# Expert phase of the routed FFN: PE step order at the chunk boundary, sync-engine load/store order, scatter pacing, and PE warm-up matmuls

A Trainium2 kernel in raw Bass, reviewed for correctness before it was run.

## The reference

~~~python
import numpy as np
import jax
import jax.numpy as jnp
def _softmax(x, axis=-1):
    return jax.nn.softmax(x, axis=axis)
def _gelu(x):
    return jax.nn.gelu(x, approximate=True)
def _silu(x):
    return jax.nn.silu(x)
def _sigmoid(x):
    return jax.nn.sigmoid(x)
def _layernorm(x, axis=-1, eps=1e-05):
    m = jnp.mean(x, axis=axis, keepdims=True)
    v = jnp.var(x, axis=axis, keepdims=True)
    return (x - m) / jnp.sqrt(v + eps)
def _scatter_add(tgt, idx, src, axis=0):
    return tgt.at[idx].add(src)
def _segment_sum(src, seg, n):
    return jax.ops.segment_sum(src, seg, n)
kernel_name = 'mk_macaron_d1_jaxref_r8_ffa20f'
def setup_inputs(seed: int=0):
    np.random.seed(seed)
    _w = jnp.asarray
    def _L0_attn_setup():
        import jax, jax.numpy as jnp
        import numpy as np
        B, S, E, H = (2, 256, 128, 16)
        D = E // H
        key = jax.random.key(seed)
        ks = jax.random.split(key, 8)
        hidden_states = jax.random.normal(ks[0], (B, S, E), dtype=jnp.float32)
        Wq = jax.random.normal(ks[1], (E, E), dtype=jnp.float32) * 0.02
        Wk = jax.random.normal(ks[2], (E, E), dtype=jnp.float32) * 0.02
        Wv = jax.random.normal(ks[3], (E, E), dtype=jnp.float32) * 0.02
        bq = jnp.zeros((E,), jnp.float32)
        bk = jnp.zeros((E,), jnp.float32)
        bv = jnp.zeros((E,), jnp.float32)
        eye = jnp.eye(E, dtype=jnp.float32)
        Wfq = eye + jax.random.normal(ks[4], (E, E), dtype=jnp.float32) * 0.02
        Wfk = eye + jax.random.normal(ks[5], (E, E), dtype=jnp.float32) * 0.02
        bfq = jnp.zeros((E,), jnp.float32)
        bfk = jnp.zeros((E,), jnp.float32)
        return dict(hidden_states=hidden_states, Wq=Wq, bq=bq, Wk=Wk, bk=bk, Wv=Wv, bv=bv, Wfq=Wfq, bfq=bfq, Wfk=Wfk, bfk=bfk)
    _L0_attn_in = _L0_attn_setup()
    def _L0_ffn_setup():
        import jax, jax.numpy as jnp
        import numpy as np
        E = 32
        K = 4
        H = 128
        F = 128
        LIMIT = 7.0
        ALPHA = 1.702
        EPS = 1e-05
        def _rmsnorm(x, scale):
            t = x * jax.lax.rsqrt(jnp.mean(x * x, axis=-1, keepdims=True) + EPS)
            return t * scale
        def _swiglu(h):
            glu = jnp.minimum(h[..., ::2], LIMIT)
            lin = jnp.clip(h[..., 1::2], -LIMIT, LIMIT)
            return glu * jax.nn.sigmoid(ALPHA * glu) * (lin + 1.0)
        key = jax.random.key(seed)
        ks = jax.random.split(key, 8)
        B, S = (1, 128)
        x = jax.random.normal(ks[0], (B, S, H), dtype=jnp.float32)
        norm_scale = jnp.ones((H,), dtype=jnp.float32)
        gate_w = jax.random.normal(ks[1], (E, H), dtype=jnp.float32) * 0.02
        gate_b = jnp.zeros((E,), dtype=jnp.float32)
        w1 = jax.random.normal(ks[2], (E, 2 * F, H), dtype=jnp.float32) * 0.02
        b1 = jnp.zeros((E, 2 * F), dtype=jnp.float32)
        w2 = jax.random.normal(ks[3], (E, H, F), dtype=jnp.float32) * 0.02
        b2 = jnp.zeros((E, H), dtype=jnp.float32)
        return {'x': x, 'norm_scale': norm_scale, 'gate_w': gate_w, 'gate_b': gate_b, 'w1': w1, 'b1': b1, 'w2': w2, 'b2': b2}
    _L0_ffn_in = _L0_ffn_setup()
    _d = {'L0_attn_hidden_states': _L0_attn_in['hidden_states'], 'L0_attn_Wq': _L0_attn_in['Wq'], 'L0_attn_bq': _L0_attn_in['bq'], 'L0_attn_Wk': _L0_attn_in['Wk'], 'L0_attn_bk': _L0_attn_in['bk'], 'L0_attn_Wv': _L0_attn_in['Wv'], 'L0_attn_bv': _L0_attn_in['bv'], 'L0_attn_Wfq': _L0_attn_in['Wfq'], 'L0_attn_bfq': _L0_attn_in['bfq'], 'L0_attn_Wfk': _L0_attn_in['Wfk'], 'L0_attn_bfk': _L0_attn_in['bfk'], 'L0_ffn_norm_scale': _L0_ffn_in['norm_scale'], 'L0_ffn_gate_w': _L0_ffn_in['gate_w'], 'L0_ffn_gate_b': _L0_ffn_in['gate_b'], 'L0_ffn_w1': _L0_ffn_in['w1'], 'L0_ffn_b1': _L0_ffn_in['b1'], 'L0_ffn_w2': _L0_ffn_in['w2'], 'L0_ffn_b2': _L0_ffn_in['b2']}
    _x0 = _d['L0_attn_hidden_states']
    _d['L0_attn_hidden_states'] = jax.random.normal(jax.random.fold_in(jax.random.key(seed), 1), (16, 256, 128), dtype=_x0.dtype)
    del _x0
    return _d
def reference(L0_attn_hidden_states, L0_attn_Wq, L0_attn_bq, L0_attn_Wk, L0_attn_bk, L0_attn_Wv, L0_attn_bv, L0_attn_Wfq, L0_attn_bfq, L0_attn_Wfk, L0_attn_bfk, L0_ffn_norm_scale, L0_ffn_gate_w, L0_ffn_gate_b, L0_ffn_w1, L0_ffn_b1, L0_ffn_w2, L0_ffn_b2):
    def _L0_attn_ref(hidden_states, Wq, bq, Wk, bk, Wv, bv, Wfq, bfq, Wfk, bfk):
        import jax, jax.numpy as jnp
        import numpy as np
        B, S, E, H = (2, 256, 128, 16)
        D = E // H
        b, s, e = hidden_states.shape
        d = e // H
        q = jax.nn.softmax((hidden_states @ Wq.T + bq) @ Wfq.T + bfq, axis=-1)
        k = jax.nn.softmax((hidden_states @ Wk.T + bk) @ Wfk.T + bfk, axis=-1)
        v = hidden_states @ Wv.T + bv
        split = lambda t: t.reshape(b, s, H, d).transpose(0, 2, 1, 3)
        q, k, v = (split(q), split(k), split(v))
        scores = jnp.einsum('bhsd,bhtd->bhst', q, k)
        probs = scores / jnp.sum(scores, axis=-1, keepdims=True)
        ctx = jnp.einsum('bhst,bhtd->bhsd', probs, v)
        return ctx.transpose(0, 2, 1, 3).reshape(b, s, e)
    def _L0_ffn_ref(x, norm_scale, gate_w, gate_b, w1, b1, w2, b2):
        import jax, jax.numpy as jnp
        import numpy as np
        E = 32
        K = 4
        H = 128
        F = 128
        LIMIT = 7.0
        ALPHA = 1.702
        EPS = 1e-05
        def _rmsnorm(x, scale):
            t = x * jax.lax.rsqrt(jnp.mean(x * x, axis=-1, keepdims=True) + EPS)
            return t * scale
        def _swiglu(h):
            glu = jnp.minimum(h[..., ::2], LIMIT)
            lin = jnp.clip(h[..., 1::2], -LIMIT, LIMIT)
            return glu * jax.nn.sigmoid(ALPHA * glu) * (lin + 1.0)
        B, S, _ = x.shape
        t = _rmsnorm(x, norm_scale)
        g = t @ gate_w.T + gate_b
        tf = t.reshape(-1, H)
        gf = g.reshape(-1, E)
        T = tf.shape[0]
        vals, idx = jax.lax.top_k(gf, K)
        w = jax.nn.softmax(vals, axis=-1)
        combine = jnp.zeros((T, E), dtype=tf.dtype).at[jnp.arange(T)[:, None], idx].add(w)
        h1 = jnp.einsum('th,efh->tef', tf, w1) + b1
        h = _swiglu(h1)
        hw = h * combine[:, :, None]
        out = jnp.einsum('tef,ehf->th', hw, w2) + combine @ b2
        return x + out.reshape(B, S, H)
    x = L0_attn_hidden_states
    x = x + 0.5 * _L0_ffn_ref(_layernorm(x, axis=-1), L0_ffn_norm_scale, L0_ffn_gate_w, L0_ffn_gate_b, L0_ffn_w1, L0_ffn_b1, L0_ffn_w2, L0_ffn_b2)
    x = x + _L0_attn_ref(_layernorm(x, axis=-1), L0_attn_Wq, L0_attn_bq, L0_attn_Wk, L0_attn_bk, L0_attn_Wv, L0_attn_bv, L0_attn_Wfq, L0_attn_bfq, L0_attn_Wfk, L0_attn_bfk)
    x = x + 0.5 * _L0_ffn_ref(_layernorm(x, axis=-1), L0_ffn_norm_scale, L0_ffn_gate_w, L0_ffn_gate_b, L0_ffn_w1, L0_ffn_b1, L0_ffn_w2, L0_ffn_b2)
    return x
_drawn_inputs = setup_inputs
def setup_inputs(seed=0):
    import zlib
    import numpy as np
    out = dict(_drawn_inputs(seed))
    spreads = {'L0_attn_bq': (0.0, 0.1),
     'L0_attn_bk': (0.0, 0.1),
     'L0_attn_bv': (0.0, 0.1),
     'L0_attn_bfq': (0.0, 0.1),
     'L0_attn_bfk': (0.0, 0.1),
     'L0_ffn_norm_scale': (1.0, 0.2),
     'L0_ffn_gate_b': (0.0, 0.1),
     'L0_ffn_b1': (0.0, 0.1),
     'L0_ffn_b2': (0.0, 0.1)}
    factors = {}
    for name, (base, spread) in spreads.items():
        noise = np.random.default_rng([zlib.crc32(name.encode()), seed]).standard_normal(out[name].shape)
        drawn = base * np.exp(spread * noise) if base else spread * noise
        out[name] = jnp.asarray(drawn.astype(out[name].dtype))
    for name, factor in factors.items():
        out[name] = (out[name] * factor).astype(out[name].dtype)
    return out
~~~

## The kernel before

This version passed the check below.

Parts that the change does not touch are left out, as marked.

~~~python
from contextlib import ExitStack
import concourse.bass as bass
from concourse import mybir
P = 128
H = 128
NTOK = 4096
NTILE = NTOK // P
NCHUNK = 2
CT = NTILE // NCHUNK
NE = 32
TOPK = 4
PAIRS = CT * TOPK
GT = 4
EW = 3 * H
ST = -(-(CT * TOPK + NE - 1) // (2 * GT)) * 2 * GT
NG = ST // GT
GW = GT * H
SLOTS = ST * P
NB = CT // 2
NHEAD = 16
HD = H // NHEAD
EPS = 1e-5
LIMIT = 7.0
NPHASE = 2 * NCHUNK
NRG = CT // GT
CG = 4
NCG = CT // CG
KVW = H + NHEAD
NGF = NCHUNK * NG
SCALAR_TILES = [t for t in range(CT) if t % GT < GT // 2]
VECTOR_TILES = [t for t in range(CT) if t % GT >= GT // 2]
COMB_A = NG + 4
CTA = 10
COMB_B = 2
CTB = 4
STORE_LAG = 5
NIDLE = 18
ALU = mybir.AluOpType
ACT = mybir.ActivationFunctionType
F32 = mybir.dt.float32
BF16 = mybir.dt.bfloat16
I32 = mybir.dt.int32
U32 = mybir.dt.uint32
X_AXIS = mybir.AxisListType.X
def sweep(eng, lead, n, tail, body, cut=None, late=None, steps=2):
    for k in range(lead):
        body(k, k % 2, k // 2)
    for first, stop, run in ((lead, cut or n, body), (cut or n, n, late)):
        if first < stop:
            assert (stop - first) % steps == 0 and first % 2 == 0
            with eng.Fori(0, (stop - first) // steps) as i:
                for j in range(steps):
                    run(i * steps + (first + j), j % 2, i * (steps // 2) + (first + j) // 2)
    for k in range(n, n + tail):
        (late or body)(k, k % 2, k // 2)
def live(k, lag, n):
    return not isinstance(k, int) or 0 <= k - lag < n
def wait_count(eng, sem, count):
    if not isinstance(count, int) or count > 0:
        eng.wait_ge(sem, count)
def build(nc, x, wq, bq, wk, bk, wvT, bv, wfqT, bfq, wfkT, bfk,
          nscale, gwT, gate_b, w12T, b1, b2, out, xs, ys):
    with ExitStack() as ctx:
        def sb(name, shape, dt=F32):
            return ctx.enter_context(nc.sbuf_tensor(name, shape, dt))
        def sem(name):
            return ctx.enter_context(nc.semaphore(name))
        X = sb("X", [P, NTILE * H])
        U = sb("U", [P, NTILE * H])
        W = sb("W", [P, NE * EW])
        YG = sb("YG", [P, PAIRS, H])
        xrow = sb("xrow", [P, 2, GW])
        xT = sb("xT", [P, 2, GW])
        glulin = sb("glulin", [P, 2, 2, GW])
        glu, lin = glulin[:, 0], glulin[:, 1]
        swish = sb("swish", [P, 2, GW])
        hid = sb("hid", [P, 2, GW])
        hidT = sb("hidT", [P, 2, GW])
        yrow = sb("yrow", [P, 2, GW])
        ident = sb("ident", [P, P])
        centre = sb("centre", [P, P])
# ... lines 82 to 156 left out
        PS = ctx.enter_context(nc.psum_tensor("PS", [P, 8, 512], F32))
        TP = [PS[:, 0, :], PS[:, 1, :]]
        H1 = [PS[:, 2:4, :].rearrange("p a n -> p (a n)"), PS[:, 4:6, :].rearrange("p a n -> p (a n)")]
        HT = PS[:, 6, :]
        YP = PS[:, 7, :]
        LOG = [PS[:, 2, 0:GT * NE], PS[:, 5, 0:GT * NE]]
        RANK = PS[:, 3, :]
        CNT = PS[0:NE, 4, 0:1]
        SPAN = PS[0:NE, 4, 2:3]
        BASE = PS[:, 4, 4:4 + NE]
        EID = PS[0:1, 4, 64:64 + ST]
        EXPERT = PS[:, 7, 384:384 + NE]
        WTOP = [PS[:, 5, 256 + c * PAIRS:256 + (c + 1) * PAIRS] for c in range(NCHUNK)]
        KV = PS[:, 6, 0:H + 2]
        CTX = PS[:, 7, 0:2 * KVW].rearrange("p (a n) -> p a n", a=2)
# ... lines 172 to 253 left out
        ZN = 8 * H
        zero = YG[:, 0:8, :].rearrange("p (o a) h -> p o (a h)", o=1)
        ZW = PAIRS // 2 * H
        NZ = SLOTS * H // (P * ZW)
        assert NZ * P * ZW == SLOTS * H
        NROUTER, NB12, NATTN, NW = 3, 3 + TOPK, 7 + 3, 1
        NCONST = 20
        def w1_pair(k):
            return W[:, bass.ds(k * (2 * EW), 2 * EW)].rearrange("p (e n) -> p e n", n=EW)[:, :, 0:2 * H]
        block = ctx.enter_context(nc.Block())
        @block.sync
        def _(sp):
            for g in range(NRG):
                t = slice(g * GT, (g + 1) * GT)
                sp.dma_start(X[:, g * GW:(g + 1) * GW].rearrange("p (t h) -> p t h", h=H), x_v[0][:, t])\
                    .then_inc(x_loaded[g], 16)
            sp.dma_start(scale_col[:], nscale).then_inc(router_loaded, 16)
            sp.dma_start(gw[:], gwT).then_inc(router_loaded, 16)
            sp.dma_start(gb_f[:], gate_b.partition_broadcast(96)).then_inc(router_loaded, 16)
            for r in range(3):
                sp.dma_start(b1_f[NE * r:NE * r + NE, :], b1).then_inc(b_loaded, 16)
            for k in range(TOPK):
                sp.dma_start(b2_s[NE * k:NE * k + NE, :], b2).then_inc(b_loaded, 16)
            sp.wait_ge(zero_ready, 1)
            for c in range(NCHUNK):
                for z in range(NZ):
                    sp.dma_start(xs[c].rearrange("(z p a) h -> z p (a h)", z=NZ, p=P)[z]
                                 .rearrange("p (o n) -> p o n", n=ZN), zero.broadcast_to([P, ZW // ZN, ZN]))\
                        .then_inc(filled[c], 16)
                if c == 0:
                    for d in range(1, NCHUNK):
                        sp.dma_start(X[:, d * CT * H:(d + 1) * CT * H].rearrange("p (t h) -> p t h", h=H),
                                     x_v[d]).then_inc(x_rest_loaded, 16)
                    sp.dma_start(W[:], w12T).then_inc(w_loaded, 16)
                    for dst, src in ((wq_s, wq), (wk_s, wk), (wfq_s, wfqT), (wfk_s, wfkT)):
                        sp.dma_start(dst[:], src).then_inc(attn_loaded, 16)
                    sp.dma_start(qkvW[:, 2 * H:3 * H], wvT).then_inc(attn_loaded, 16)
                    sp.dma_start(bqk_s[:, 0:1], bq).then_inc(attn_loaded, 16)
                    sp.dma_start(bqk_s[:, 1:2], bk).then_inc(attn_loaded, 16)
                    for n, src in enumerate((bfq, bfk, bv)):
                        sp.dma_start(abias_f[:, n * H:(n + 1) * H], src.partition_broadcast(96)).then_inc(attn_loaded, 16)
            sp.wait_ge(bias_ready, 2)
            for q in range(3):
                sp.dma_start(b1_3[q:q + 1, :].rearrange("o (e n) -> o e n", n=2 * H), b1_p[NE * q:NE * q + NE, :])\
                    .then_inc(b1_spread, 16)
            def experts(f):
                def load(c, k, r):
                    t0 = f * (NGF + 3) + c * NG
                    wait_count(sp, turned, k + (t0 - 4 if c == 0 and isinstance(k, int) and k < 2 else t0 - 1))
                    sp.dma_start(xrow[:, r, :], xs_v[c][bass.ds(k, 1)].rearrange("g p n -> (g p) n"))\
                        .then_inc(xrow_loaded[r], 16)
                def store(c, k, r):
                    sp.wait_ge(yrow_ready, k + (f * NGF + c * NG + 1))
                    sp.dma_start(ys_v[c][bass.ds(k, 1)].rearrange("g p n -> (g p) n"), yrow[:, r, :])\
                        .then_inc(yrow_stored[r], 16)
                lead = STORE_LAG + 1
                for c in range(NCHUNK):
                    sp.wait_ge(scattered[c], 16 * PAIRS * (f + 1))
                    for k in range(lead):
                        load(c, k, k % 2)
                        if k >= STORE_LAG:
                            store(c, k - STORE_LAG, (k - STORE_LAG) % 2)
                        elif c:
                            store(c - 1, NG - STORE_LAG + k, (NG - STORE_LAG + k) % 2)
                    with sp.Fori(0, (NG - lead) // 2) as i:
                        for r in range(2):
                            load(c, i * 2 + (lead + r), r)
                            store(c, i * 2 + (lead + r - STORE_LAG), (r + STORE_LAG) % 2)
                for k in range(NG - STORE_LAG, NG):
                    store(NCHUNK - 1, k, k % 2)
            for f in range(2):
                experts(f)
            for c in range(NCHUNK):
                for g in range(NCG):
                    sp.wait_ge(b2_added, NCHUNK + c + 1)
                    done = PAIRS * (NCHUNK + c) + CG * TOPK * (g + 1)
                    sp.wait_ge(combined, done - TOPK if done == PAIRS * NPHASE else done)
                    t = c * CT + g * CG
                    n = CG - 1 if t + CG == NTILE else CG
                    sp.dma_start(out_v[c * NCG + g][:, 0:n], X[:, t * H:(t + n) * H].rearrange("p (t h) -> p t h", h=H))\
                        .then_inc(out_stored, 16)
            sp.wait_ge(combined, PAIRS * NPHASE)
            sp.dma_start(out_v[NTILE // CG - 1][:, CG - 1], X[:, (NTILE - 1) * H:NTILE * H]).then_inc(out_stored, 16)
            sp.wait_ge(out_stored, 16 * (NCHUNK * NCG + 1))
        @block.gpsimd
        def _(pool):
# ... lines 340 to 352 left out
            step(g.memset(headcol[:], 1.0))
            step(g.memset(ones[:], 1.0))
            step(g.iota(expert_no[:], [[1, NE]], base=0, channel_multiplier=0, allow_small_or_imprecise_dtypes=True))
            step(g.iota(slot_no[:], [[1, ST]], base=0, channel_multiplier=0, allow_small_or_imprecise_dtypes=True))
            step(g.iota(steps128[:], [[P, CT]], base=0, channel_multiplier=0, allow_small_or_imprecise_dtypes=True))
            pool.wait_ge(const_step, made[0])
            step(g.affine_select(out=ident[:], in_=ident[:], compare_op=ALU.not_equal, fill=1.0, base=0,
# ... lines 360 to 376 left out
            assert made[0] == NCONST
            pool.wait_ge(const_step, made[0])
            for q in range(NRG):
                ch = chosen[:, q * GT * TOPK * NE:(q + 1) * GT * TOPK * NE].rearrange("p (t k e) -> p t k e", k=TOPK, e=NE)
                two = pairsum[:].rearrange("p (t k e) -> p t k e", k=2, e=NE)
                m = mask[:, q * GT * NE:(q + 1) * GT * NE]
                pool.wait_ge(chosen_ready, q + 1)
                wait_count(pool, mask_ready, q)
                with nc.allow_low_precision(reason="sums of at most one 1, then of at most four"):
                    g.tensor_tensor(two, ch[:, :, 0:2], ch[:, :, 2:4], ALU.add).then_inc(pairs_ready, 1)
                    pool.wait_ge(pairs_ready, q + 1)
                    g.tensor_tensor(m.rearrange("p (t e) -> p t e", e=NE), two[:, :, 0], two[:, :, 1], ALU.add)\
                        .then_inc(mask_ready, 1)
                    if q < NRG - 1:
                        pool.wait_ge(mask_ready, q + 1)
                        wait_count(pool, tsum_ready, q)
                        g.tensor_tensor(halves[:], m[:, 0:2 * NE], m[:, 2 * NE:4 * NE], ALU.add).then_inc(halves_ready, 1)
                        pool.wait_ge(halves_ready, q + 1)
                        g.tensor_tensor(tsum[:, q * NE:(q + 1) * NE], halves[:, 0:NE], halves[:, NE:2 * NE], ALU.add)\
                            .then_inc(tsum_ready, 1)
            def keep_to_experts(f, c, i):
                k, part = divmod((36 * i + (2750 if c else -50)) // 10, 10)
                if k < 1:
                    return
                if part >= 7 and k < NGF:
                    pool.wait_ge(xT_ready, f * NGF + k + 1)
                elif part >= 5 and k >= 3:
                    pool.wait_ge(hidT_ready, f * NGF + k - 2)
                elif part >= 2:
                    pool.wait_ge(turned, f * (NGF + 3) + k + 1)
                elif k > 1:
                    pool.wait_ge(multiplied, f * (NGF + 2) + k - 1)
            def keep_to_front(i):
                if 20 <= i < 32 and (i - 20) % 3 == 0:
                    pool.wait_ge(mask_ready, NRG + (i - 20) // 3 + 1)
                elif i == 31:
                    pool.wait_ge(counted, NCHUNK)
                elif i == 33:
                    pool.wait_ge(based, 2 * NCHUNK)
                elif i == 35:
                    pool.wait_ge(fold_done, 1)
                elif 36 <= i < 36 + NE // 2:
                    pool.wait_ge(w_ready, i - 35)
                elif i == 54:
                    pool.wait_ge(b2_copied, 2)
                elif i == 58:
                    pool.wait_ge(b2_done, 1)
                elif i == 61:
                    pool.wait_ge(b2_added, 1)
            def keep_to_attention(c, i):
                ph = NCHUNK + c
                k, part = divmod((i - 9 - 2 * c) * 355 // 100, 10)
                if 0 <= k <= NB + 1 and part < 4:
                    pool.wait_ge(qkv_turned, c * (NB + 2) + k + 1)
                elif 2 <= k <= NB + 2:
                    pool.wait_ge(ctx_kv_done, c * (NB + 1) + k - 1)
                elif i == 47 or i == 49:
                    pool.wait_ge(logits_done, ph * NRG + (i - 45) // 2)
                elif 53 <= i < 53 + 2 * NRG and i % 2:
                    pool.wait_ge(mask_ready, ph * NRG + (i - 51) // 2)
                elif i == 61:
                    pool.wait_ge(counted, ph + 1)
            def keep_to_b2(i):
# ... lines 440 to 443 left out
            def scatter(ph):
                c = ph % NCHUNK
                pool.wait_ge(u_done, CT // 2 * (ph + 1))
                pool.wait_ge(u2_done, CT // 2 * (ph + 1))
                pool.wait_ge(rows_ready, CT * ph + (GT if ph else 1))
                if ph < NCHUNK:
                    pool.wait_ge(filled[c], 16 * NZ)
                for t in range(CT):
# ... lines 452 to 455 left out
                    for k in range(TOPK):
# ... lines 457 to 463 left out
                        pool.indirect_dma_start(
                            out=xs[c], out_offset=bass.IndirectOffsetOnAxis(ap=row[:, i:i + 1], axis=0),
                            in_=U[:, (c * CT + t) * H:(c * CT + t + 1) * H], in_offset=None,
                        ).then_inc(scattered[c], 16)
            def gather(ph):
                c = ph % NCHUNK
                for r in range(2):
                    pool.wait_ge(yrow_stored[r], 16 * (NG // 2) * (ph + 1))
                if ph == 0:
                    for d in range(NCHUNK):
# ... lines 474 to 496 left out
        def _(act):
# ... lines 498 to 501 left out
            def route(ph, n):
# ... lines 503 to 505 left out
                if ph >= NCHUNK:
                    act.wait_ge(scattered[c], 16 * PAIRS * (ph // NCHUNK))
                def rows(first, stop):
                    for t in SCALAR_TILES[first:stop]:
# ... lines 510 to 515 left out
                for q in range(NRG):
                    Q = ph * NRG + q
                    act.wait_ge(uT_done, Q + 1)
                    wait_count(act, logits_done, Q - 1)
                    a.activation(tT[:, q % 2, :], TP[q % 2], ACT.Copy, scale=scale_col[:, 0:1]).then_inc(tT_done, 1)
                    if q == 0:
                        rows(GT, CT // 2)
# ... lines 523 to 533 left out
            def experts(f):
                g0, t0, m0 = f * NGF, f * (NGF + 3), f * (NGF + 2)
                def step(k, r, m):
                    s = 1 - r
                    if live(k, 4, NGF):
                        act.wait_ge(multiplied, k + (m0 - 1))
                        wait_count(act, yrow_stored[r], (m + (g0 // 2 - 2)) * 16)
                        a.activation(yrow[:, r, :], YP, ACT.Copy).then_inc(yrow_ready, 1)
                    if live(k, 2, NGF):
                        act.wait_ge(glu_ready, k + (g0 - 1))
                        wait_count(act, hid_ready, k + (g0 - 3))
                        a.activation(swish[:, r, :], glu[:, r, :], ACT.Gelu_apprx_sigmoid).then_inc(swish_ready, 1)
                    if live(k, 3, NGF):
                        act.wait_ge(turned, k + (t0 + 1))
                        wait_count(act, multiplied, k + (m0 - 2))
                        a.activation(hidT[:, s, :], HT, ACT.Copy).then_inc(hidT_ready, 1)
                    if live(k, 0, NGF):
                        act.wait_ge(turned, k + (t0 + 1))
                        wait_count(act, multiplied, k + (m0 - 1))
                        a.activation(xT[:, r, :], TP[r], ACT.Copy, bias=1.0).then_inc(xT_ready, 1)
                sweep(act, 8, NGF, 4, step, steps=4)
            def attention(c, n):
# ... lines 556 to 590 left out
            def shifted_w1(k, r, m):
                act.wait_ge(shift_done, k + 1)
                a.activation(w1_pair(k), TP[r].rearrange("p (e n) -> p e n", e=2), ACT.Copy).then_inc(w_ready, 1)
            sweep(act, 0, NE // 2, 0, shifted_w1)
            def add_b2(f):
# ... lines 596 to 608 left out
        def _(dve):
# ... lines 610 to 633 left out
            def route(ph, n, between=None):
# ... lines 635 to 639 left out
                if ph >= NCHUNK:
                    dve.wait_ge(scattered[c], 16 * PAIRS * (ph // NCHUNK))
                for t in VECTOR_TILES:
                    i = (c * CT + t) * H
# ... lines 644 to 652 left out
                for q in range(NRG):
                    Q = ph * NRG + q
# ... lines 655 to 688 left out
                v.tensor_tensor(dlog[:].rearrange("p (t k) -> p t k", k=TOPK), t8[:, :, 0:TOPK],
                                t8[:, :, 0:1].broadcast_to(tk), ALU.subtract).then_inc(dlog_ready, 1)
                dve.wait_ge(counted, ph + 1)
                link(v.tensor_copy(counts[:], CNT))
# ... lines 693 to 759 left out
            def split(src, rest, dst):
# ... lines 761 to 764 left out
                link(v.tensor_tensor(rest[64:96, :], rest[64:96, :], dst[64:96, :], ALU.subtract))
                v.tensor_copy(dst[64:96, :], rest[64:96, :]).then_inc(bias_ready, 1)
            class Combine:
                def __init__(self, t, r, m, c, f):
# ... lines 769 to 782 left out
            def experts(f):
                g0, t0, m0 = f * NGF, f * (NGF + 3), f * (NGF + 2)
                def step(k, r, adding=None):
# ... lines 786 to 791 left out
                    if live(k, 1, NGF):
                        dve.wait_ge(multiplied, k + m0)
                        wait_count(dve, swish_ready, k + (g0 - 2))
                        v.tensor_scalar(glu[:, s, :].rearrange("p (q f) -> p q f", q=GT), h1[:, 0],
                                        LIMIT, None, ALU.min).then_inc(glu_ready, 1)
                    add(1)
                    if live(k, 1, NGF):
                        wait_count(dve, hid_ready, k + (g0 - 2))
                        v.tensor_scalar(lin[:, s, :].rearrange("p (q f) -> p q f", q=GT), h1[:, 1],
                                        -LIMIT, LIMIT, ALU.max, ALU.min).then_inc(lin_ready, 1)
                    add(2)
                    if live(k, 1, NGF):
                        dve.wait_ge(swish_ready, k + g0)
                        dve.wait_ge(lin_ready, k + g0)
                        if live(k, 3, NGF):
                            dve.wait_ge(turned, k + (t0 + 1))
                        v.scalar_tensor_tensor(hid[:, s, :], lin[:, s, :], 1.0, swish[:, s, :], ALU.add, ALU.mult)\
                            .then_inc(hid_ready, 1)
                    add(3)
                    if adding and f == 0:
# ... lines 812 to 825 left out
            def combine(ph, first, stop):
# ... lines 827 to 833 left out
                for tiles in pairs:
# ... lines 835 to 839 left out
                    for k in range(TOPK):
                        for t in tiles:
# ... lines 842 to 846 left out
                            v.scalar_tensor_tensor(part if k < TOPK - 1 else xt, YG[:, t * TOPK + k, :], wtop[:, w:w + 1],
                                                   part if k else xt, ALU.mult, ALU.add).then_inc(combined, 1)
                    if ph < NCHUNK:
                        for t in (t0, t0 + 1):
                            dve.wait_ge(combined, PAIRS * ph + TOPK * (t0 + 2) - 2 + t % 2 + 1)
                            stats(c * CT + t, c)
            def attention(c, n):
                n0, a0, b0 = c * NB, c * (NB + 2), c * (NB + 1)
                normalise(c, 2, n, slice(0, CT))
                def step(k, r):
# ... lines 857 to 863 left out
                    if live(k, 1, NB):
                        dve.wait_ge(qkv_turned, k + (a0 + 1))
                        v.tensor_reduce(nmax[:, s, :].rearrange("p (a b) -> p a b", a=2),
                                        PS[:, 2 + 2 * s:4 + 2 * s, 0:2 * H].rearrange("p a (b h) -> p a b h", b=2),
                                        X_AXIS, ALU.max, negate=True).then_inc(nmax_ready, 1)
                    add(0)
                    if live(k, 3, NB):
# ... lines 871 to 975 left out
        def _(pe):
            te = nc.tensor
            def turn(dst, src, n):
                for q in range(n):
                    last = te.transpose(dst[:, q * P:(q + 1) * P], src[:, q * H:(q + 1) * H], ident[:])
                return last
            def route(ph):
                c = ph % NCHUNK
                def turned(q):
                    pe.wait_ge(u_done, CT // 2 * ph + (q + 1) * (GT // 2))
                    pe.wait_ge(u2_done, CT // 2 * ph + (q + 1) * (GT // 2))
                    wait_count(pe, tT_done, ph * NRG + q - 1)
                    t0 = (c * CT + q * GT) * H
                    turn(TP[q % 2], U[:, t0:t0 + GW], GT).then_inc(uT_done, 1)
                def scores(q):
                    pe.wait_ge(tT_done, ph * NRG + q + 1)
# ... lines 992 to 995 left out
                    if ph == q == 0:
                        pe.wait_ge(bias_ready, 1)
                    te.matmul(LOG[q % 2].rearrange("p (t e) -> p t e", e=NE), parts_on[:],
                              gb_p[:].rearrange("p (o e) -> p o e", o=1).broadcast_to([96, GT, NE]), start=False, stop=True)\
                        .then_inc(logits_done, 1)
                def rank(q):
# ... lines 1002 to 1006 left out
                    if q == NRG - 1:
                        for i in range(GT):
                            last = te.matmul(CNT, own[i], ones[:, 0:1], start=False, stop=(i == GT - 1))
                        last.then_inc(counted, 1)
                    te.matmul(RANK[:, first:stop], before[:], mask[:, first:stop], start=(q == 0), stop=False)
                    for i in range(GT - 1):
                        n = GT - 1 - i
                        te.matmul(RANK[:, first + (i + 1) * NE:stop].rearrange("p (t e) -> p t e", e=NE), ones[:],
                                  own[i].rearrange("p (o e) -> p o e", o=1).broadcast_to([P, n, NE]),
                                  start=False, stop=(q == NRG - 1 and n == 1))
                    if q < NRG - 1:
                        pe.wait_ge(tsum_ready, ph * (NRG - 1) + q + 1)
                        ts = tsum[:, q * NE:(q + 1) * NE]
                        te.matmul(CNT, ts, ones[:, 0:1], start=(q == 0), stop=False)
                        te.matmul(RANK[:, stop:end].rearrange("p (t e) -> p t e", e=NE), ones[:],
                                  ts.rearrange("p (o e) -> p o e", o=1).broadcast_to([P, (end - stop) // NE, NE]),
                                  start=False, stop=False)
                turned(0)
                for q in range(NRG):
                    if q + 1 < NRG:
                        turned(q + 1)
                    scores(q)
                    if q >= 2:
                        rank(q - 2)
                rank(NRG - 2)
                rank(NRG - 1)
                pe.wait_ge(ntiles_ready, ph + 1)
                te.matmul(SPAN, ends[:], ntiles[:], start=True, stop=True)
                te.matmul(BASE, ntiles[:, 0:1].broadcast_to([NE, P]), starts128[:], start=True, stop=True)\
                    .then_inc(spans_done, 1)
                pe.wait_ge(ended_ready, ph + 1)
                pe.wait_ge(based, 2 * ph + 2)
                te.matmul(EID, ones[0:NE, 0:1], ended[:], start=True, stop=True).then_inc(eid_done, 1)
            def experts(f):
                g0 = f * NGF
                def experts_of(g):
                    _, es = nc.values_load_multi_w_load_instructions(
                        eid[0:1, bass.ds(g * GT, GT)], engines=[te.engine], min_val=0, max_val=(NE - 1) * EW,
                        skip_runtime_bounds_check_because="the router cuts them to NE - 1 times EW")
                    return es
                def step(k, r, m):
                    s = 1 - r
                    if live(k, 0, NGF):
                        pe.wait_ge(xrow_loaded[r], (m + (g0 // 2 + 1)) * 16)
                        wait_count(pe, xT_ready, k + (g0 - 1))
                        last = turn(TP[r], xrow[:, r, :], GT)
                        if not live(k, 3, NGF):
                            last.then_inc(turned, 1)
                    if live(k, 3, NGF):
                        pe.wait_ge(hid_ready, k + (g0 - 2))
                        wait_count(pe, hidT_ready, k + (g0 - 3))
                        turn(HT, hid[:, s, :], GT).then_inc(turned, 1)
                    if live(k, 1, NGF):
                        es = experts_of(k - 1)
                        pe.wait_ge(xT_ready, k + g0)
                        wait_count(pe, glu_ready, k + (g0 - 2))
                        wait_count(pe, lin_ready, k + (g0 - 2))
                        for q in range(GT):
                            h1 = H1[s][:, q * 2 * H:(q + 1) * 2 * H]
                            last = te.matmul(h1, xT[:, s, q * P:(q + 1) * P], W[:, bass.ds(es[q], 2 * H)],
                                             start=True, stop=True)
                        if not live(k, 3, NGF):
                            last.then_inc(multiplied, 1)
                    if live(k, 3, NGF):
                        es = experts_of(k - 3)
                        pe.wait_ge(hidT_ready, k + (g0 - 2))
                        wait_count(pe, yrow_ready, k + (g0 - 3))
                        for q in range(GT):
                            y = YP[:, q * H:(q + 1) * H]
                            last = te.matmul(y, hidT[:, s, q * P:(q + 1) * P], W[:, bass.ds(es[q] + 2 * H, H)],
                                             start=True, stop=True)
                        last.then_inc(multiplied, 1)
                sweep(pe, 8, NGF, 3, step, steps=8)
            def attention(c):
                n0 = c * NB
                def step(k, r, m):
                    s = 1 - r
                    if live(k, 1, NB):
                        pe.wait_ge(aT_ready, k + n0)
                        wait_count(pe, v_copied, (k + (n0 - 2)) * 2)
                        for i in range(2):
                            o = PS[:, 2 + 2 * s + i, 0:3 * H]
                            te.matmul(o, parts_on[:], abias_p[:], start=True, stop=False)
                            te.matmul(o, aT[:, s, i * P:(i + 1) * P], qkvW[:], start=False, stop=True)
                    if live(k, 0, NB):
                        pe.wait_ge(arow_ready, (k + (n0 + 1)) * 2)
                        wait_count(pe, aT_ready, k + n0)
                        last = turn(PS[:, 0, :], arow[:, r, :], 2)
                        if not live(k, 2, NB):
                            last.then_inc(qkv_turned, 1)
                    if live(k, 2, NB):
                        pe.wait_ge(esm_ready, (k + (n0 - 1)) * 4)
                        wait_count(pe, qT_ready, k + (n0 - 2))
                        for i in range(2):
                            last = te.transpose(PS[:, 1, i * P:(i + 1) * P], esm[:, r, 2 * i, :], ident[:])
                        last.then_inc(qkv_turned, 1)
                    if live(k, 3, NB):
                        pe.wait_ge(kvd_ready, (k + (n0 - 2)) * 2)
                        pe.wait_ge(qT_ready, k + (n0 - 2))
                        wait_count(pe, attn_done, k + (n0 - 3))
                        for i in range(2):
                            last = te.matmul(CTX[:, i, :], qT[:, s, i * P:(i + 1) * P], kvd[:, s, :],
                                             start=True, stop=True)
                        if not live(k, 2, NB):
                            last.then_inc(ctx_kv_done, 1)
                    if live(k, 2, NB):
                        pe.wait_ge(v_copied, (k + (n0 - 1)) * 2)
                        wait_count(pe, kvd_ready, (k + (n0 - 2)) * 2)
                        for i in range(2):
                            last = te.matmul(KV, esm[:, r, 2 * i + 1, :], vext[:, r, i, :], start=(i == 0), stop=(i == 1))
                        last.then_inc(ctx_kv_done, 1)
                sweep(pe, 4, NB, 3, step, steps=4)
            pe.wait_ge(const_step, NCONST)
            for i in range(NIDLE):
# ... lines 1121 to 1127 left out
            for n, wf in enumerate((wfq_s, wfk_s)):
                last = te.matmul(PS[0:96, 7, n * H:(n + 1) * H], bqk_s[:, n:n + 1].broadcast_to([P, 96]), wf[:],
                                 start=True, stop=True)
            last.then_inc(fold_done, 1)
            def add_b2(f):
                for c in range(NCHUNK):
# ... lines 1134 to 1136 left out
                    for b in range(NRG):
                        last = turn(PS[:, b, :], place[:, b * GW:(b + 1) * GW], GT)
                    last.then_inc(b2_turned, 1)
                for c in range(NCHUNK):
                    for i in range(2):
                        pe.wait_ge(b2_copied, 2 * (f * NCHUNK + c) + i + 1)
                        for t in range(CT // 2):
                            last = te.matmul(PS[:, (0 if c else 4) + 2 * i + t // GT, t % GT * H:(t % GT + 1) * H],
                                             weightsT[c][i][:, t * P:(t + 1) * P], b2_s[:], start=True, stop=True)
                    last.then_inc(b2_done, 1)
            pe.wait_ge(w_loaded, 16 * NW)
            pe.wait_ge(b1_spread, 16 * 3)
            pe.wait_ge(centre_ready, 1)
            def shift(k, r, m):
                wait_count(pe, w_ready, k - 1)
                o = TP[r].rearrange("p (e n) -> p e n", e=2)
                te.matmul(o, centre[:], w1_pair(k), start=True, stop=False)
                te.matmul(o, overH[:], b1_3[:, bass.ds(k * (4 * H), 4 * H)].rearrange("p (e n) -> p e n", e=2),
                          start=False, stop=True)\
                    .then_inc(shift_done, 1)
            sweep(pe, 2, NE // 2, 0, shift)
            pe.wait_ge(w_ready, NE // 2)
            pe.wait_ge(b_loaded, 16 * NB12)
            pe.wait_ge(fold_copied, 2)
            pe.wait_ge(rows_ready, CT * NCHUNK)
            add_b2(0)
            for f in range(2):
                pe.wait_ge(route_done, (f + 1) * NCHUNK)
                pe.wait_ge(rows_ready, CT * (f + 1) * NCHUNK)
                if f == 0:
                    pe.wait_ge(b2_added, NCHUNK)
                experts(f)
                pe.wait_ge(yrow_ready, (f + 1) * NGF)
                if f == 0:
                    pe.wait_ge(bias_ready, 3)
                    for c in range(NCHUNK):
                        if c:
                            pe.wait_ge(rows_ready, CT * (NCHUNK + c))
                        attention(c)
                        route(NCHUNK + c)
            add_b2(1)
def kernel(L0_attn_hidden_states, L0_attn_Wq, L0_attn_bq, L0_attn_Wk, L0_attn_bk, L0_attn_Wv, L0_attn_bv,
           L0_attn_Wfq, L0_attn_bfq, L0_attn_Wfk, L0_attn_bfk, L0_ffn_norm_scale, L0_ffn_gate_w, L0_ffn_gate_b,
           L0_ffn_w1, L0_ffn_b1, L0_ffn_w2, L0_ffn_b2):
    import numpy as np
    import concourse.bacc as bacc
    from concourse.bass_utils import run_bass_kernel_spmd
    arr = {n: np.asarray(a) for n, a in (
        ("x", L0_attn_hidden_states), ("wq", L0_attn_Wq), ("bq", L0_attn_bq), ("wk", L0_attn_Wk), ("bk", L0_attn_bk),
        ("wv", L0_attn_Wv), ("bv", L0_attn_bv), ("wfq", L0_attn_Wfq), ("bfq", L0_attn_bfq), ("wfk", L0_attn_Wfk),
        ("bfk", L0_attn_bfk), ("nscale", L0_ffn_norm_scale), ("gw", L0_ffn_gate_w), ("gb", L0_ffn_gate_b),
        ("w1", L0_ffn_w1), ("b1", L0_ffn_b1), ("w2", L0_ffn_w2), ("b2", L0_ffn_b2))}
    w1 = arr["w1"].reshape(NE, H, 2, H)
# ... lines 1190 to 1198 left out
    ]
    nc = bacc.Bacc("TRN2", target_bir_lowering=False, num_devices=1)
    arrays, args = {}, []
    for name, a in laid:
        a = np.ascontiguousarray(a)
        arrays["in_" + name] = a
        args.append(nc.dram_tensor("in_" + name, a.shape, mybir.dt.from_np(a.dtype), kind="ExternalInput").ap())
    out = nc.dram_tensor("out", (NTOK, H), F32, kind="ExternalOutput").ap()
    xs = [nc.dram_tensor(f"xs{c}", (SLOTS, H), F32, kind="Internal").ap() for c in range(NCHUNK)]
    ys = [nc.dram_tensor(f"ys{c}", (SLOTS, H), F32, kind="Internal").ap() for c in range(NCHUNK)]
# ... lines 1209 to 1212 left out
~~~

## The change

The change aims to keep the tensor engine busy and at full clock through the expert phase. A burst of idle matmuls into `YP` is issued just before `experts(f)`, timed by the progress of the chunk 0 scatter. At the boundary between chunks, PE does the work that needs no new rows first, and the sync engine stores group 19 before it waits for chunk 1. The b1 spread is issued ahead of the second zero fill, and the chunk 1 scatter is paced half a group earlier.

~~~diff
--- before.py
+++ after.py
@@ -34,8 +34,9 @@
 COMB_B = 2
 CTB = 4
 STORE_LAG = 5
 NIDLE = 18
+NIDLE_E = 22
 ALU = mybir.AluOpType
 ACT = mybir.ActivationFunctionType
 F32 = mybir.dt.float32
 BF16 = mybir.dt.bfloat16
@@ -291,12 +292,12 @@
                     sp.dma_start(bqk_s[:, 0:1], bq).then_inc(attn_loaded, 16)
                     sp.dma_start(bqk_s[:, 1:2], bk).then_inc(attn_loaded, 16)
                     for n, src in enumerate((bfq, bfk, bv)):
                         sp.dma_start(abias_f[:, n * H:(n + 1) * H], src.partition_broadcast(96)).then_inc(attn_loaded, 16)
-            sp.wait_ge(bias_ready, 2)
-            for q in range(3):
-                sp.dma_start(b1_3[q:q + 1, :].rearrange("o (e n) -> o e n", n=2 * H), b1_p[NE * q:NE * q + NE, :])\
-                    .then_inc(b1_spread, 16)
+                    sp.wait_ge(bias_ready, 2)
+                    for q in range(3):
+                        sp.dma_start(b1_3[q:q + 1, :].rearrange("o (e n) -> o e n", n=2 * H),
+                                     b1_p[NE * q:NE * q + NE, :]).then_inc(b1_spread, 16)
             def experts(f):
                 def load(c, k, r):
                     t0 = f * (NGF + 3) + c * NG
                     wait_count(sp, turned, k + (t0 - 4 if c == 0 and isinstance(k, int) and k < 2 else t0 - 1))
@@ -307,14 +308,16 @@
                     sp.dma_start(ys_v[c][bass.ds(k, 1)].rearrange("g p n -> (g p) n"), yrow[:, r, :])\
                         .then_inc(yrow_stored[r], 16)
                 lead = STORE_LAG + 1
                 for c in range(NCHUNK):
+                    if c:
+                        store(c - 1, NG - STORE_LAG, (NG - STORE_LAG) % 2)
                     sp.wait_ge(scattered[c], 16 * PAIRS * (f + 1))
                     for k in range(lead):
                         load(c, k, k % 2)
                         if k >= STORE_LAG:
                             store(c, k - STORE_LAG, (k - STORE_LAG) % 2)
-                        elif c:
+                        elif c and k:
                             store(c - 1, NG - STORE_LAG + k, (NG - STORE_LAG + k) % 2)
                     with sp.Fori(0, (NG - lead) // 2) as i:
                         for r in range(2):
                             load(c, i * 2 + (lead + r), r)
@@ -394,9 +397,9 @@
                         pool.wait_ge(halves_ready, q + 1)
                         g.tensor_tensor(tsum[:, q * NE:(q + 1) * NE], halves[:, 0:NE], halves[:, NE:2 * NE], ALU.add)\
                             .then_inc(tsum_ready, 1)
             def keep_to_experts(f, c, i):
-                k, part = divmod((36 * i + (2750 if c else -50)) // 10, 10)
+                k, part = divmod((36 * i + (2750 if c else -100)) // 10, 10)
                 if k < 1:
                     return
                 if part >= 7 and k < NGF:
                     pool.wait_ge(xT_ready, f * NGF + k + 1)
@@ -1043,20 +1046,24 @@
                     _, es = nc.values_load_multi_w_load_instructions(
                         eid[0:1, bass.ds(g * GT, GT)], engines=[te.engine], min_val=0, max_val=(NE - 1) * EW,
                         skip_runtime_bounds_check_because="the router cuts them to NE - 1 times EW")
                     return es
-                def step(k, r, m):
+                def turn_rows(k, r, m, count):
+                    pe.wait_ge(xrow_loaded[r], (m + (g0 // 2 + 1)) * 16)
+                    wait_count(pe, xT_ready, k + (g0 - 1))
+                    last = turn(TP[r], xrow[:, r, :], GT)
+                    if count:
+                        last.then_inc(turned, 1)
+                def turn_hid(k, s):
+                    pe.wait_ge(hid_ready, k + (g0 - 2))
+                    wait_count(pe, hidT_ready, k + (g0 - 3))
+                    return turn(HT, hid[:, s, :], GT)
+                def step(k, r, m, rows_last=False):
                     s = 1 - r
-                    if live(k, 0, NGF):
-                        pe.wait_ge(xrow_loaded[r], (m + (g0 // 2 + 1)) * 16)
-                        wait_count(pe, xT_ready, k + (g0 - 1))
-                        last = turn(TP[r], xrow[:, r, :], GT)
-                        if not live(k, 3, NGF):
-                            last.then_inc(turned, 1)
-                    if live(k, 3, NGF):
-                        pe.wait_ge(hid_ready, k + (g0 - 2))
-                        wait_count(pe, hidT_ready, k + (g0 - 3))
-                        turn(HT, hid[:, s, :], GT).then_inc(turned, 1)
+                    if live(k, 0, NGF) and not rows_last:
+                        turn_rows(k, r, m, not live(k, 3, NGF))
+                    if live(k, 3, NGF) and not rows_last:
+                        turn_hid(k, s).then_inc(turned, 1)
                     if live(k, 1, NGF):
                         es = experts_of(k - 1)
                         pe.wait_ge(xT_ready, k + g0)
                         wait_count(pe, glu_ready, k + (g0 - 2))
@@ -1066,8 +1073,11 @@
                             last = te.matmul(h1, xT[:, s, q * P:(q + 1) * P], W[:, bass.ds(es[q], 2 * H)],
                                              start=True, stop=True)
                         if not live(k, 3, NGF):
                             last.then_inc(multiplied, 1)
+                    if rows_last:
+                        turn_hid(k, s)
+                        turn_rows(k, r, m, True)
                     if live(k, 3, NGF):
                         es = experts_of(k - 3)
                         pe.wait_ge(hidT_ready, k + (g0 - 2))
                         wait_count(pe, yrow_ready, k + (g0 - 3))
@@ -1075,9 +1085,21 @@
                             y = YP[:, q * H:(q + 1) * H]
                             last = te.matmul(y, hidT[:, s, q * P:(q + 1) * P], W[:, bass.ds(es[q] + 2 * H, H)],
                                              start=True, stop=True)
                         last.then_inc(multiplied, 1)
-                sweep(pe, 8, NGF, 3, step, steps=8)
+                for k in range(8):
+                    step(k, k % 2, k // 2)
+                with pe.Fori(0, (NG - 8) // 8) as i:
+                    for j in range(8):
+                        step(i * 8 + (8 + j), j % 2, i * 4 + (8 + j) // 2)
+                step(NG, 0, NG // 2, rows_last=True)
+                for k in range(NG + 1, NG + 8):
+                    step(k, k % 2, k // 2)
+                with pe.Fori(0, (NGF - NG - 8) // 8) as i:
+                    for j in range(8):
+                        step(i * 8 + (NG + 8 + j), j % 2, i * 4 + (NG + 8 + j) // 2)
+                for k in range(NGF, NGF + 3):
+                    step(k, k % 2, k // 2)
             def attention(c):
                 n0 = c * NB
                 def step(k, r, m):
                     s = 1 - r
@@ -1164,8 +1186,11 @@
                 pe.wait_ge(route_done, (f + 1) * NCHUNK)
                 pe.wait_ge(rows_ready, CT * (f + 1) * NCHUNK)
                 if f == 0:
                     pe.wait_ge(b2_added, NCHUNK)
+                pe.wait_ge(scattered[0], 16 * (PAIRS * (f + 1) - 4))
+                for i in range(NIDLE_E):
+                    te.matmul(YP, ones[:], ones[:, 0:1].broadcast_to([P, GW]), start=True, stop=True)
                 experts(f)
                 pe.wait_ge(yrow_ready, (f + 1) * NGF)
                 if f == 0:
                     pe.wait_ge(bias_ready, 3)
~~~

## The check

The check is the build for the chip, then a run in the instruction-level simulator with its race detector on. The run must end, and the outputs must be finite and agree with the reference within bounds. The ways it can end:

A. it passes
B. a data race: two accesses to the same memory (SBUF, PSUM or DRAM) that nothing orders, a PSUM bank conflict among them
C. a semaphore race: a wait that different increments can meet, or an increment or clear that is not ordered with a wait and can change what the wait sees
D. deadlock or hang: instructions wait on each other for ever, whether the build finds the cycle, the simulator stops, or the run times out
E. NaN or inf turns up in an output or on the way
F. wrong values: finite, but they differ from the reference by more than the check allows
G. a read of memory that was never written or still holds another tile's data, or an access out of bounds
H. the build refuses the kernel: no space, an operand or instruction that the hardware rules do not allow, or a check of the builder such as low-precision accumulation
I. the chip stops the program with an error

## The review, before the run

Constants: `NG` = 24, `NGF` = 48, `PAIRS` = 64, `TOPK` = 4.

**PE step 24 (`rows_last`).** The order becomes h1(23), `turn_hid`, `turn_rows`, y(21).
- `turned` still rises once per step: `turn_hid` drops its increment and `turn_rows(..., True)` carries it. PE is in order, so the count of 25 covers both transposes. The total stays 51 per f, which matches `t0 = f * (NGF + 3)`.
- ScalarE step 24 needs `turned` 25 for hidT(21) and xT(24). y(21) needs `hidT_ready` 22, and PE has already issued both turns by then.
- `turn_hid` needs `hid_ready` 22, from DVE step 22. That step needs only PE step 22 and ScalarE step 23. There is no cycle.
- Banks: h1(23) writes banks 4 and 5 after `glu_ready` and `lin_ready` reach 22. HT waits for `hidT_ready` 21 and TP[0] for `xT_ready` 23. All are safe.

**Loop split.** The steps are 0–7, 8–23 (2×8), 24, 25–31, 32–47 (2×8) and 48–50. The `r` and `m` expressions agree with `k % 2` and `k // 2`. All 51 steps run once.

**Sync order.** `store(0,19)` now precedes the wait on `scattered[1]`.
- It needs `yrow_ready` 20, from ScalarE step 23, which needs `multiplied` 22 and nine odd stores (1..17). All come from chunk 0, so it does not need load(1,0).
- Stores 20..23 follow at k = 1..4, so none is lost or doubled.
- load(1,2) waits for `turned` 25, which is now on the row transpose that reads `xrow[0]`. Safe.

**b1 spread before fill 1.** `bias_ready` 2 comes from DVE after `b_loaded`, issued earlier. The shown waiter on `filled[1]` is the chunk 1 scatter. Scatter 0 already paced itself on `w_ready`, which needs `b1_spread`, so `bias_ready` 2 cannot depend on scatter 1. The zero source in `YG` is still protected by `filled`.

**Pacing at −100.** The last index, 63, gives 216: k = 21, part 6, so a wait for `hidT_ready` 19. That is reachable from chunk 0 rows alone.

**Idle matmuls into bank 7.** Shapes are 128×128 by 128×512, one bank, `start=True`.
- For f = 0, `add_b2(0)` already wrote the whole of bank 7, and `b2_added` 2 closes its reads.
- For f = 1, the CTX reads precede the `u_done`/`u2_done` waits of route 3. EXPERT reads should precede `route_done` and `rows_ready`, though that code is not shown.
- `y` later overwrites with `start=True`, so values are unchanged.

**The new wait on `scattered[0]`.** This is the least trusted place: `pe.wait_ge(scattered[0], 16 * (PAIRS * (f + 1) - 4))`. It asks for 960 of 1024 at f = 0 and 1984 of 2048 at f = 1.
- All 64 indirect DMAs of a chunk add 16 to this one semaphore. Pool issues the last four without any shown wait for earlier ones to complete; `keep_to_front` and `keep_to_attention` wait only on compute semaphores.
- DMAs 60..63 can therefore be in flight with earlier ones. Any 60 completions, or partial increments of more, reach 960.
- The Trainium skill's page "DMA: Bandwidth & Descriptors" says that in-flight DMAs sharing a semaphore can fill each other's count, and that only the full count means that all has landed.
- Every other DMA wait shown uses a full count (`16 * PAIRS * (f + 1)`, `16 * NZ`, `16 * NB12`) or a semaphore per slot (`x_loaded[g]`, `xrow_loaded[r]`, `yrow_stored[r]`).
- No data hangs on the wait, since `xrow_loaded` orders the rows. Values would be right, but a detector that checks semaphores themselves has cause to refuse it. It passes only if same-queue completions count as ordered.

**Deadlock on that wait.** The first 60 scatters need at most `b2_done` 1 (i = 58), already behind PE. Safe.

Chances: A 0.32, B 0.05, C 0.55, D 0.03, E 0.005, F 0.015, G 0.01, H 0.015, I 0.005.

Forecast: C.

## The result

The version failed with a semaphore race.

~~~text
SemaphoreRace: PE (I-5794) waits for semaphore $147 scattered0 >= 960, which can be met by Pool (I-473) (incremented it to 16), Pool (I-476) (incremented it to 32), Pool (I-479) (incremented it to 48), Pool (I-482) (incremented it to 64), Pool (I-486) (incremented it to 80), Pool (I-489) (incremented it to 96), Pool (I-492) (incremented it to 112), Pool (I-495) (incremented it to 128), Pool (I-498) (incremented it to 144), Pool (I-501) (incremented it to 160), Pool (I-504) (incremented it to 176), Pool (I-507) (incremented it to 192), Pool (I-510) (incremented it to 208), Pool (I-513) (incremented it to 224), Pool (I-516) (incremented it to 240), Pool (I-519) (incremented it to 256), Pool (I-523) (incremented it to 272), Pool (I-526) (incremented it to 288), Pool (I-529) (incremented it to 304), Pool (I-532) (incremented it to 320), Pool (I-536) (incremented it to 336), Pool (I-539) (incremented it to 352), Pool (I-542) (incremented it to 368), Pool (I-546) (incremented it to 384), Pool (I-549) (incremented it to 400), Pool (I-552) (incremented it to 416), Pool (I-556) (incremented it to 432), Pool (I-559) (incremented it to 448), Pool (I-562) (incremented it to 464), Pool (I-566) (incremented it to 480), Pool (I-569) (incremented it to 496), Pool (I-573) (incremented it to 512), [cut]
~~~

## The repair

A later version passed the same check. Against the failing version:

~~~diff
--- before.py
+++ after.py
@@ -29,19 +29,19 @@
 NGF = NCHUNK * NG
 SCALAR_TILES = [t for t in range(CT) if t % GT < GT // 2]
 VECTOR_TILES = [t for t in range(CT) if t % GT >= GT // 2]
 COMB_A = NG + 4
 CTA = 10
 COMB_B = 2
 CTB = 4
 STORE_LAG = 5
 NIDLE = 18
-NIDLE_E = 22
+NIDLE_E = (18, 34)
 ALU = mybir.AluOpType
 ACT = mybir.ActivationFunctionType
 F32 = mybir.dt.float32
 BF16 = mybir.dt.bfloat16
 I32 = mybir.dt.int32
 U32 = mybir.dt.uint32
 X_AXIS = mybir.AxisListType.X
 def sweep(eng, lead, n, tail, body, cut=None, late=None, steps=2):
     for k in range(lead):
@@ -1181,20 +1181,19 @@
             pe.wait_ge(b_loaded, 16 * NB12)
             pe.wait_ge(fold_copied, 2)
             pe.wait_ge(rows_ready, CT * NCHUNK)
             add_b2(0)
             for f in range(2):
                 pe.wait_ge(route_done, (f + 1) * NCHUNK)
                 pe.wait_ge(rows_ready, CT * (f + 1) * NCHUNK)
                 if f == 0:
                     pe.wait_ge(b2_added, NCHUNK)
-                pe.wait_ge(scattered[0], 16 * (PAIRS * (f + 1) - 4))
-                for i in range(NIDLE_E):
+                for i in range(NIDLE_E[f]):
                     te.matmul(YP, ones[:], ones[:, 0:1].broadcast_to([P, GW]), start=True, stop=True)
                 experts(f)
                 pe.wait_ge(yrow_ready, (f + 1) * NGF)
                 if f == 0:
                     pe.wait_ge(bias_ready, 3)
                     for c in range(NCHUNK):
                         if c:
                             pe.wait_ge(rows_ready, CT * (NCHUNK + c))
                         attention(c)
~~~

## Why

The fault is the new line in the PE stream, `pe.wait_ge(scattered[0], 16 * (PAIRS * (f + 1) - 4))`. `CT` is 16 and `TOPK` is 4, so `PAIRS` is 64. At f = 0 the wait asks for 16 × 60 = 960, which is the value in the message: "PE (I-5794) waits for semaphore $147 scattered0 >= 960".

`scattered[0]` is raised by the indirect DMAs in `scatter(ph)`, each ending in `.then_inc(scattered[c], 16)`. One pass over chunk 0 issues 64 of them, so the semaphore stands at 1024 after the first pass. Within a pass, Pool waits for no completion of an earlier scatter before issuing the next in the lines shown. The pacing helpers wait on compute semaphores such as `w_ready`, `mask_ready`, `xT_ready` and `turned`.

Several scatters may therefore be in flight together, and no wait shown fixes the order in which they complete. A wait for all 1024 can be met only when every one has finished. A wait for 960 can be met by any 60 of the 64, and any member of such a set may be the last to land. The message opens with the very first increment, "Pool (I-473) (incremented it to 16)", and lists one increment after another. The list is cut after the increment to 512, so the rest of it is not visible.

The earlier version used this semaphore only at full counts in the lines shown, for example `sp.wait_ge(scattered[c], 16 * PAIRS * (f + 1))`, and it passed. The same kind of wait also stands in the DVE and ScalarE `route` functions.

The repair deletes the partial-count wait. That line alone removes the reported race, because no wait for 960 is left to be met in different ways.

This is a cure and not a silencing of the check, since no data depended on the wait. The idle matmuls read `ones` and write `YP`. Within `experts(f)` the rows reach PE through `xrow_loaded[r]`, and the sync engine loads them only after the full-count wait on `scattered[c]`. What the deletion gives up is the coupling of the warm-up burst to the progress of the scatter.

The other repair lines turn `NIDLE_E` from 22 into `(18, 34)` and index it by `f`. They change how many idle matmuls run in each round and have nothing to do with the race. The remaining edits of the failing version are untouched by the repair diff and passed with it: the `rows_last` step, the split loops, the moved store, the earlier b1 spread and the new pacing constant.

Three points are not settled. The message, as far as it is shown, names the wait of the first round only. By the same arithmetic the f = 1 wait asks for 1984 of 2048 and should be open to the same objection (not run). Whether a full-count wait in that place would have passed is also not run. Nothing shown compares the speed of the versions.

## On a chip

On a chip the wait would release at an unpredictable moment, but the values would not suffer, because by the code no data depends on it: it paces the warm-up matmuls into `YP`, and the rows are ordered by other waits. The Trainium skill's page "DMA: Bandwidth & Descriptors" says that a gpsimd-issued DMA raises its semaphore by single steps from 16 engines, so 64 scatters with 15 steps each already make 960 with none of them complete. Harm would come if a later edit took this wait as proof that particular rows had landed; no chip run is shown.

## The review in hindsight

The review was right in both cause and letter. The deciding step was to turn the wait into numbers, 960 of 1024, and to ask which increments could make up that number: "Any 60 completions, or partial increments of more, reach 960." Comparing it with the full-count waits elsewhere on DMA semaphores then made the line stand out. It also separated the data question from the semaphore question, noting that `xrow_loaded` orders the rows, and so did not drift to F or B.

One real weakness is the escape it left open: "It passes only if same-queue completions count as ordered". The Trainium skill's page "DMA: Bandwidth & Descriptors", which the review had already cited, says that sharing a queue or an engine does not order two DMAs. That text closes the escape as far as the chip goes and gave reason for less than 0.32 on A, though it does not describe the race check.

## What to carry to other kernels

When a change adds a wait on a DMA semaphore, work out its value and compare it with the sum of all increments that may have been issued by that point. Where the DMAs behind that sum may all be in flight together and share one semaphore, a wait below that sum does not tell which of them have landed. This matters even for a wait that only paces work, since the race check failed here on a wait that guarded no data. To follow the progress of a stream, use a semaphore per in-flight slot, or, where no data depends on the wait, leave it out.
